# A change to a kernel

A Trainium2 kernel in Tile for eight cores. Each change is traced through the code before it is run; then its result is given, and at the end why.

## The inputs

From the reference program:

~~~python
kernel_name = 'mk_adj_resnorm_d1_adj_512_d124f0'
_drawn_inputs = setup_float32
def setup_float32(seed: int = 0):
    np.random.seed(seed)
    _w = jnp.asarray
    def _rec_inputs():
        import jax
        import jax.numpy as jnp
        _gk = jax.random.key(0)
        x = -0.0005963 + 1.001 * jax.random.normal(jax.random.fold_in(_gk, 1), (3327, 512), jnp.float32)
        _w = (1.0 + jnp.arange(3327, dtype=jnp.float32)) ** -0.5
        _w = _w / _w.mean()
        _pij = jnp.clip(0.00480914 * _w[:, None] * _w[None, :], 0.0, 1.0)
        _a = jax.random.uniform(jax.random.fold_in(_gk, 2), (3327, 3327)) < _pij
        _af = _a.astype(jnp.float32)
        adj = _af
        return x, adj
    x, adj = _rec_inputs()
    def _L0_gnn_setup():
        import jax, jax.numpy as jnp
        import numpy as np
        N = 6144
        D_IN = 512
        D_OUT = 512
        DENSITY = 0.005
        key = jax.random.key(0)
        ks = jax.random.split(key, 12)
        x = jax.random.normal(ks[0], (N, D_IN), dtype=jnp.float32)
        adj_a = (jax.random.uniform(ks[1], (N, N)) < DENSITY).astype(jnp.float32)
        adj_b = (jax.random.uniform(ks[2], (N, N)) < DENSITY).astype(jnp.float32)
        W_sa = jax.random.normal(ks[3], (D_IN, D_OUT), dtype=jnp.float32) * (1.414 / np.sqrt(D_IN + D_OUT))
        a_sa = jax.random.normal(ks[4], (1, 2 * D_OUT), dtype=jnp.float32) * (1.414 / np.sqrt(1 + 2 * D_OUT))
        stdv = 1.0 / np.sqrt(D_OUT)
        W_gcnb = jax.random.uniform(ks[5], (D_IN, D_OUT), minval=-stdv, maxval=stdv, dtype=jnp.float32)
        b_gcnb = jax.random.uniform(ks[6], (D_OUT,), minval=-stdv, maxval=stdv, dtype=jnp.float32)
        s = 1.0 / np.sqrt(2 * D_IN)
        Wa = jax.random.uniform(ks[7], (1, 2 * D_IN), minval=-s, maxval=s, dtype=jnp.float32)
        ba = jax.random.uniform(ks[8], (1,), minval=-s, maxval=s, dtype=jnp.float32)
        Wb = jax.random.uniform(ks[9], (1, 2 * D_IN), minval=-s, maxval=s, dtype=jnp.float32)
        bb = jax.random.uniform(ks[10], (1,), minval=-s, maxval=s, dtype=jnp.float32)
        return {'x': x, 'adj_a': adj_a, 'adj_b': adj_b, 'W_sa': W_sa, 'a_sa': a_sa, 'W_gcnb': W_gcnb, 'b_gcnb': b_gcnb, 'Wa': Wa, 'ba': ba, 'Wb': Wb, 'bb': bb}
    _L0_gnn_all = _L0_gnn_setup()
    _L0_gnn_in = {k: v for k, v in _L0_gnn_all.items() if k in ('W_sa', 'a_sa', 'W_gcnb', 'b_gcnb', 'Wa', 'ba', 'Wb', 'bb', )}
    del _L0_gnn_all
    return {
        "x": x,
        "adj": adj,
        "L0_gnn_W_sa": _L0_gnn_in["W_sa"],
        "L0_gnn_a_sa": _L0_gnn_in["a_sa"],
        "L0_gnn_W_gcnb": _L0_gnn_in["W_gcnb"],
        "L0_gnn_b_gcnb": _L0_gnn_in["b_gcnb"],
        "L0_gnn_Wa": _L0_gnn_in["Wa"],
        "L0_gnn_ba": _L0_gnn_in["ba"],
        "L0_gnn_Wb": _L0_gnn_in["Wb"],
        "L0_gnn_bb": _L0_gnn_in["bb"],
    }
def setup_float32(seed=0):
    import zlib
    import numpy as np
    out = dict(_drawn_inputs(seed))
    spreads = {}
    factors = {'L0_gnn_a_sa': 3.283, 'L0_gnn_b_gcnb': 21.63, 'L0_gnn_Wa': 3.196}
    for name, (base, spread) in spreads.items():
        noise = np.random.default_rng([zlib.crc32(name.encode()), seed]).standard_normal(out[name].shape)
        drawn = base * np.exp(spread * noise) if base else spread * noise
        out[name] = jnp.asarray(drawn.astype(out[name].dtype))
    for name, factor in factors.items():
        out[name] = (out[name] * factor).astype(out[name].dtype)
    return out
def setup_inputs():
    return {k: jnp.asarray(v).astype(jnp.bfloat16) for k, v in setup_float32(0).items()}
~~~

## The kernel

This version passes the check below.

~~~python
from contextlib import ExitStack
from concourse import bass, mybir
from concourse.expressions import smax, smin
N = 3327
D = 512
NB = 26
RI = 416
JG = 832
TILES = [(0, 128), (128, 128), (256, 96), (352, 64)]
XCH = [(0, 4), (4, 8), (8, 14), (14, 20), (20, 26)]
ACH = [(0, 8), (8, 16), (16, 26)]
F32 = mybir.dt.float32
BF = mybir.dt.bfloat16
I16 = mybir.dt.int16
AF = mybir.ActivationFunctionType
OP = mybir.AluOpType
ET = mybir.EngineType
def input_shard_spec():
    return {}
def kernel(tc, ins, outs):
    with ExitStack() as es:
        body(tc, ins, outs, es)
def body(tc, ins, outs, es):
    nc = tc.nc
    x, adj = ins["x"], ins["adj"]
    wsa, asa = ins["L0_gnn_W_sa"], ins["L0_gnn_a_sa"]
    wg, bg = ins["L0_gnn_W_gcnb"], ins["L0_gnn_b_gcnb"]
    Wa, ba, Wb, bb = ins["L0_gnn_Wa"], ins["L0_gnn_ba"], ins["L0_gnn_Wb"], ins["L0_gnn_bb"]
    out = outs[0]
    def jbase(a):
        return JG * a - (1 if a >= 1 else 0)
    big = es.enter_context(tc.sbuf_pool(name="big", bufs=1))
    wk = es.enter_context(tc.sbuf_pool(name="wk", bufs=2))
    sm = es.enter_context(tc.sbuf_pool(name="sm", bufs=1))
    ps_misc = es.enter_context(tc.psum_pool(name="ps_misc", bufs=2))
    ps_st = es.enter_context(tc.psum_pool(name="ps_st", bufs=2))
    ps_acc = es.enter_context(tc.psum_pool(name="ps_acc", bufs=1))
    es.enter_context(tc.manual_schedule(engines={ET.PE, ET.DVE, ET.Activation, ET.Pool, ET.SP}))
    xs = big.tile([128, NB, D], BF, name="xs")
    adjn = big.tile([128, 13, JG], BF, name="adjn")
    at = big.tile([128, NB, RI], BF, name="at")
    ex = big.tile([128, NB, RI], BF, name="ex")
    ws = big.tile([128, 4, D], BF, name="ws")
    wgs = big.tile([128, 4, D], BF, name="wgs")
    bg_b = sm.tile([128, D], BF, name="bg_b")
    wrow = sm.tile([24, 128], BF, name="wrow")
    gbias = sm.tile([128, 2], BF, name="gbias")
    ident_f = sm.tile([128, 128], F32, name="ident_f")
    ident = sm.tile([128, 128], BF, name="ident")
    ones_f = sm.tile([128, 1], F32, name="ones_f")
    acc = sm.tile([128, 2, RI], F32, name="acc")
    mhalf = sm.tile([128, 1], F32, name="mhalf")
    nc.gpsimd.memset(ident_f[:], 1.0)
    nc.gpsimd.affine_select(out=ident_f[:], in_=ident_f[:], compare_op=OP.is_equal, fill=0.0,
                            base=0, pattern=[[-1, 128]], channel_multiplier=1)
    nc.vector.tensor_copy(ident[:], ident_f[:])
    nc.gpsimd.memset(ones_f[:], 1.0)
    nc.gpsimd.memset(mhalf[:], -0.5)
    nc.scalar.dma_start(out=ws[:], in_=wsa[:, :].rearrange("(t p) o -> p t o", p=128))
    nc.scalar.dma_start(out=wrow[0:8, :], in_=asa[0, :].rearrange("(t p) -> t p", p=128))
    nc.scalar.dma_start(out=wrow[8:16, :], in_=Wa[0, :].rearrange("(t p) -> t p", p=128))
    nc.scalar.dma_start(out=wrow[16:24, :], in_=Wb[0, :].rearrange("(t p) -> t p", p=128))
    nc.scalar.preload_act_table(AF.Exp)
    def load_x(eng, c):
        b0, b1 = XCH[c]
        for a in range(4):
            r0 = jbase(a) + 32 * b0
            eng.dma_start(
                out=xs[32 * a:32 * a + 32, b0:b1, :],
                in_=x[r0:r0 + 32 * (b1 - b0), :].rearrange("(b c) d -> c b d", c=32))
    def load_adj(eng, c):
        b0, b1 = ACH[c]
        for a in range(4):
            c0 = jbase(a) + 32 * b0
            eng.dma_start(
                out=adjn[32 * a:32 * a + 32, :, 32 * b0:32 * b1],
                in_=adj[bass.ds(st, RI), c0:c0 + 32 * (b1 - b0)].rearrange("(g r) c -> r g c", r=32))
    pid = nc.sync.partition_id()
    st = nc.sync.snap(smax(smin(pid * RI - smin(pid >> 1, 1), 7 * RI - 1), 0), min_val=0, max_val=7 * RI - 1)
    xo = []
    for t, (i0, n) in enumerate(TILES):
        xt = sm.tile([128, D], BF, name=f"xo{t}")
        nc.sync.dma_start(out=xt[:n, :], in_=x[bass.ds(st + i0, n), :])
        xo.append(xt)
    load_adj(nc.sync, 0)
    load_x(nc.sync, 0)
    load_x(nc.sync, 1)
    load_adj(nc.sync, 1)
    load_x(nc.sync, 2)
    load_adj(nc.sync, 2)
    load_x(nc.sync, 3)
    load_x(nc.sync, 4)
    nc.sync.dma_start(out=wgs[:], in_=wg[:, :].rearrange("(t p) o -> p t o", p=128))
    nc.sync.dma_start(out=gbias[:, 0:1], in_=ba[None, :].partition_broadcast(128))
    nc.sync.dma_start(out=gbias[:, 1:2], in_=bb[None, :].partition_broadcast(128))
    nc.sync.dma_start(out=bg_b[:], in_=bg[None, :].partition_broadcast(128))
    aw = sm.tile([128, 24], BF, name="aw")
    wtt = sm.tile([128, 4, D], BF, name="wtt")
    pw = ps_misc.tile([128, 1024], BF, name="pm")
    nc.tensor.transpose(pw[:, :24], wrow[:, :], ident[:24, :24])
    nc.scalar.copy(aw[:], pw[:, :24])
    for q in range(2):
        pq = ps_st.tile([128, 2, D], BF, name="pst")
        for k in range(2):
            for dt in range(4):
                ot = 2 * q + k
                nc.tensor.transpose(pq[:, k, 128 * dt:128 * dt + 128], ws[:, dt, 128 * ot:128 * ot + 128], ident[:, :])
        if q == 0:
            nc.scalar.copy(wtt[:, 0:2, :], pq[:])
        else:
            nc.vector.tensor_copy(wtt[:, 2:4, :], pq[:])
    pv = ps_misc.tile([128, 4, 2], F32, name="pm")
    for dt in range(4):
        for ot in range(4):
            nc.tensor.matmul(pv[:, dt, :], wtt[:, ot, 128 * dt:128 * dt + 128], aw[:, ot:ot + 5:4],
                             start=(ot == 0), stop=(ot == 3))
    vf = sm.tile([128, 4, 2], F32, name="vf")
    vhl = sm.tile([128, 4, 2, 2], BF, name="vhl")
    nc.vector.tensor_copy(vf[:], pv[:])
    nc.vector.tensor_copy(vhl[:, :, :, 0], vf[:])
    nc.vector.tensor_tensor(vhl[:, :, :, 1], vf[:], vhl[:, :, :, 0], OP.subtract)
    psA = [ps_acc.tile([128, D], F32, name=f"psA{dt}") for dt in range(4)]
    def mm_a(b, dt):
        nc.tensor.matmul(psA[dt][:, :RI], xs[:, b, 128 * dt:128 * dt + 128], at[:, b, :],
                         start=(b == 0), stop=(b == NB - 1))
    def transpose_adj(b):
        nc.vector.transpose(
            at[:, b:b + 2, :].rearrange("p b (g r) -> p g b r", r=32),
            adjn[:, :, 32 * b:32 * b + 64].rearrange("p g (b r) -> p g b r", r=32))
    xT = sm.tile([128, 4, RI], BF, name="xT")
    for h in range(2):
        pt = ps_st.tile([128, 2, D], BF, name="pst")
        for k in range(2):
            dt = 2 * h + k
            for t, (i0, n) in enumerate(TILES):
                nc.tensor.transpose(pt[:, k, i0:i0 + n], xo[t][:n, 128 * dt:128 * dt + 128], ident[:n, :n])
        nc.scalar.copy(xT[:, 2 * h:2 * h + 2, :], pt[:, :, :RI])
    psr = ps_misc.tile([32, 13, 2], F32, name="pm")
    for q in range(13):
        for dt in range(4):
            nc.tensor.matmul(psr[:, q, :], xT[:, dt, 32 * q:32 * q + 32], vhl[:, dt, 1, :],
                             start=(dt == 0), stop=(dt == 3))
    srm = sm.tile([32, 13], F32, name="srm")
    srh = sm.tile([32, 13], F32, name="srh")
    nc.vector.tensor_copy(srh[:], psr[:, :, 0])
    nc.vector.tensor_tensor(srm[:], srh[:], psr[:, :, 1], OP.add)
    srg = sm.tile([32, 8, 13], F32, name="srg")
    with tc.collective(replica_groups=[list(range(8))], shared_outs=[srg[:]], sems=1) as cc:
        (recv,) = cc.sems
        inc = cc.remote_dma_broadcast_einops(srg[:], srm[:], remote_sem=recv, repeat="R p f -> S p R f")
        cc.wait_inc(recv, inc, acquire=[srg[:]])
    nc.vector.memset(adjn[32:64, :, 0:1], 0.0)
    for b in range(0, 8, 2):
        transpose_adj(b)
    for b in range(0, 2):
        for dt in range(4):
            mm_a(b, dt)
    psl = ps_misc.tile([128, D], F32, name="pm")
    for k in range(8):
        nc.tensor.matmul(psl[:, :RI], vhl[:, k // 2, 0, k % 2:k % 2 + 1].to_broadcast([128, 128]), xT[:, k // 2, :],
                         start=(k == 0), stop=(k == 7))
    slb = sm.tile([128, RI], F32, name="slb")
    nc.scalar.mul(slb[:], psl[:, :RI], 0.99)
    sr = sm.tile([128, NB], F32, name="sr")
    sr01 = sm.tile([128, NB], F32, name="sr01")
    sr99 = sm.tile([128, NB], F32, name="sr99")
    srm01 = sm.tile([128, NB], F32, name="srm01")
    for a in range(4):
        nc.scalar.copy(sr[32 * a:32 * a + 32, :].rearrange("p (h f) -> p h f", h=2), srg[:, 2 * a:2 * a + 2, :])
    nc.vector.tensor_scalar(sr01[:], sr[:], 0.01, None, OP.mult)
    nc.vector.tensor_scalar(sr99[:], sr[:], 0.99, None, OP.mult)
    nc.vector.tensor_scalar(srm01[:], sr[:], -0.01, None, OP.mult)
    y2 = sm.tile([128, 4, RI], BF, name="y2")
    def make_e(b0):
        tmp = wk.tile([128, 2, RI], F32, name="tmp")
        mk = wk.tile([128, 2, RI], I16, name="mk")
        b = b0 + 1
        nc.vector.tensor_scalar(tmp[:, 0, :], slb[:], sr[:, b0:b0 + 1], sr01[:, b0:b0 + 1], OP.add, OP.max)
        nc.scalar.activation(tmp[:, 1, :], slb[:], AF.Relu, bias=sr99[:, b:b + 1], scale=1.0)
        nc.scalar.activation(ex[:, b, :], tmp[:, 1, :], AF.Exp, bias=srm01[:, b:b + 1], scale=-1.0)
        nc.scalar.activation(ex[:, b0, :], tmp[:, 0, :], AF.Exp, scale=-1.0)
        nc.vector.tensor_scalar(mk[:], at[:, b0:b0 + 2, :], 0.0, -1.0, OP.not_equal, OP.mult)
        return mk
    def mask_e(b0, mk):
        e16 = ex[:, b0:b0 + 2, :].bitcast(I16)
        nc.vector.tensor_tensor(e16, e16, mk[:], OP.bitwise_and)
        if b0 == 0:
            nc.gpsimd.tensor_copy(acc[:], ex[:, b0:b0 + 2, :])
        else:
            nc.gpsimd.tensor_tensor(acc[:], acc[:], ex[:, b0:b0 + 2, :], OP.add)
    for b in range(2, 8):
        for dt in range(4):
            mm_a(b, dt)
    prev = None
    for k in range(13):
        mk = make_e(2 * k)
        if k < 9:
            transpose_adj(8 + 2 * k)
            if k < 7:
                for b in (8 + 2 * k, 9 + 2 * k):
                    for dt in range(4):
                        mm_a(b, dt)
            if k == 8:
                for dt in range(4):
                    for b in range(NB - 4, NB):
                        mm_a(b, dt)
        if prev is not None:
            mask_e(*prev)
        prev = (2 * k, mk)
        if k == 10:
            for dt in range(4):
                nc.scalar.copy(y2[:, dt, :], psA[dt][:, :RI])
    mask_e(*prev)
    half = sm.tile([128, 2], F32, name="half")
    nc.vector.tensor_scalar(half[:], gbias[:], 0.5, None, OP.mult)
    gates, bts, eps = [], [], []
    def stage_b(t):
        i0, n = TILES[t]
        pb = ps_st.tile([128, D], F32, name="pst")
        for dt in range(4):
            nc.tensor.matmul(pb[:n, :], y2[:, dt, i0:i0 + n], wgs[:, dt, :], start=(dt == 0), stop=(dt == 3))
        pg = ps_misc.tile([128, D], F32, name="pm")
        for dt in range(4):
            nc.tensor.matmul(pg[:n, 2:3], xT[:, dt, i0:i0 + n], vhl[:, dt, 0, 0:1], start=(dt == 0), stop=(dt == 3))
        for dt in range(4):
            nc.tensor.matmul(pg[:n, 0:2], xT[:, dt, i0:i0 + n], aw[:, 12 + dt:21 + dt:8], start=(dt == 0), stop=False)
        for dt in range(4):
            nc.tensor.matmul(pg[:n, 0:2], y2[:, dt, i0:i0 + n], aw[:, 8 + dt:17 + dt:8], start=False, stop=(dt == 3))
        g = sm.tile([128, 2], F32, name=f"g{t}")
        for q in range(2):
            nc.scalar.activation(g[:n, q:q + 1], pg[:n, q:q + 1], AF.Tanh, bias=half[:n, q:q + 1], scale=0.5)
        nc.vector.tensor_scalar(g[:n, :], g[:n, :], 0.5, 0.5, OP.mult, OP.add)
        ep = sm.tile([128, 1], F32, name=f"ep{t}")
        nc.scalar.activation(ep[:n, :], pg[:n, 2:3], AF.Exp, scale=0.01)
        bt = sm.tile([128, D], F32, name=f"bt{t}")
        nc.scalar.activation(bt[:n, :], pb[:n, :], AF.Copy, scale=g[:n, 1:2])
        nc.vector.scalar_tensor_tensor(bt[:n, :], bg_b[:n, :], g[:n, 1:2], bt[:n, :], OP.mult, OP.add)
        eps.append(ep)
        gates.append(g)
        bts.append(bt)
    everys = [sm.tile([n, 8, D], BF, name=f"every{t}") for t, (i0, n) in enumerate(TILES)]
    cc = es.enter_context(tc.collective(replica_groups=[list(range(8))], shared_outs=[e[:] for e in everys], sems=4))
    def stage_a(t, pe):
        i0, n = TILES[t]
        y1 = wk.tile([128, 4, 128], BF, name="y1")
        nc.vector.tensor_copy(y1[:, 0:2, :n], pe[:, 0:2, :])
        nc.scalar.copy(y1[:, 2:4, :n], pe[:, 2:4, :])
        pd = ps_misc.tile([128, D], F32, name="pm")
        for k in range(2):
            nc.tensor.matmul(pd[:n, 0:1], acc[:, k, i0:i0 + n], ones_f[:, 0:1], start=(k == 0), stop=(k == 1))
        sa = sm.tile([128, 1], F32, name=f"sa{t}")
        nc.vector.tensor_scalar(sa[:n, :], eps[t][:n, :], 1e-5, pd[:n, 0:1], OP.mult, OP.add)
        nc.vector.reciprocal(sa[:n, :], sa[:n, :])
        nc.vector.tensor_tensor(sa[:n, :], sa[:n, :], gates[t][:n, 0:1], OP.mult)
        pz = ps_st.tile([128, D], F32, name="pst")
        for dt in range(4):
            nc.tensor.matmul(pz[:n, :], y1[:, dt, :n], ws[:, dt, :], start=(dt == 0), stop=(dt == 3))
        z = wk.tile([128, D], F32, name="z")
        nc.vector.scalar_tensor_tensor(z[:n, :], pz[:n, :], sa[:n, :], bts[t][:n, :], OP.mult, OP.add)
        nc.scalar.activation(z[:n, :], z[:n, :], AF.Tanh, scale=0.5)
        y = wk.tile([128, D], F32, name="y")
        nc.vector.scalar_tensor_tensor(y[:n, :], z[:n, :], 0.5, xo[t][:n, :], OP.mult, OP.add)
        stt = sm.tile([128, 6], F32, name=f"st{t}")
        nc.vector.bn_stats(stt[:n, :], y[:n, :])
        mv = sm.tile([128, 2], F32, name=f"mv{t}")
        nc.vector.bn_aggr(mv[:n, :], stt[:n, :])
        rs = sm.tile([128, 1], F32, name=f"rs{t}")
        nc.vector.tensor_scalar(rs[:n, :], mv[:n, 1:2], 1e-5, None, OP.add)
        nc.gpsimd.tensor_tensor(rs[:n, :], rs[:n, :], mhalf[:n, :], OP.pow)
        res = sm.tile([n, D], BF, name=f"res{t}")
        nc.vector.tensor_scalar(res[:, :], y[:n, :], mv[:n, 0:1], rs[:n, :], OP.subtract, OP.mult)
        every = everys[t]
        inc = cc.remote_dma_broadcast_einops(every[:], res[:], remote_sem=cc.sems[t], repeat="R p f -> S p R f")
        cc.wait_inc(cc.sems[t], inc, acquire=[every[:]])
        nc.sync.dma_start(out=out[i0:i0 + n, :], in_=every[:, 0, :])
        nc.sync.dma_start(out=out[RI:2 * RI, :][i0:i0 + n, :], in_=every[:, 1, :])
        nc.sync.dma_start(out=out[2 * RI - 1:N, :].rearrange("(r q) d -> q r d", r=6)[i0:i0 + n],
                          in_=every[:, 2:8, :])
    for t in range(4):
        stage_b(t)
    pend = None
    for t, (i0, n) in enumerate(TILES):
        pe = ps_acc.tile([128, 4, n], F32, name=f"psA{t}")
        for b in range(NB):
            for dt in range(4):
                nc.tensor.matmul(pe[:, dt, :], xs[:, b, 128 * dt:128 * dt + 128], ex[:, b, i0:i0 + n],
                                 start=(b == 0 and dt == 0), stop=(b == NB - 1), skip_group_check=True)
            if t > 0 and b == 7:
                stage_a(*pend)
        pend = (t, pe)
    stage_a(*pend)
~~~

## The check

Each version is built for the chip and then run in the instruction-level simulator with its race detector on. The run must end, and the outputs must be finite and agree with the reference within bounds. A version can fail by a data race, a semaphore race, a deadlock, NaN or inf, wrong values, a read of memory that it has not written, or a refusal by the build. The simulator fills memory that was never written with NaN and refuses most reads of bytes that still belong to an earlier tile. Tile gives a tile its slot at its first write; tiles of one tag take their slots in the order in which the code first writes them, while other ready work may be reordered; a deadlock over slots is found when the kernel is built.

## Change 1, to the kernel above

~~~diff
--- before.py
+++ after.py
@@ -32,7 +32,7 @@
     big = es.enter_context(tc.sbuf_pool(name="big", bufs=1))
     wk = es.enter_context(tc.sbuf_pool(name="wk", bufs=2))
     sm = es.enter_context(tc.sbuf_pool(name="sm", bufs=1))
-    ps_misc = es.enter_context(tc.psum_pool(name="ps_misc", bufs=2))
+    ps_misc = es.enter_context(tc.psum_pool(name="ps_misc", bufs=1))
     ps_st = es.enter_context(tc.psum_pool(name="ps_st", bufs=2))
     ps_acc = es.enter_context(tc.psum_pool(name="ps_acc", bufs=1))
     es.enter_context(tc.manual_schedule(engines={ET.PE, ET.DVE, ET.Activation, ET.Pool, ET.SP}))
@@ -43,23 +43,20 @@
     ws = big.tile([128, 4, D], BF, name="ws")
     wgs = big.tile([128, 4, D], BF, name="wgs")
     bg_b = sm.tile([128, D], BF, name="bg_b")
-    wrow = sm.tile([24, 128], BF, name="wrow")
+    arow = sm.tile([8, 128], BF, name="arow")
+    wrow = sm.tile([16, 128], BF, name="wrow")
     gbias = sm.tile([128, 2], BF, name="gbias")
     ident_f = sm.tile([128, 128], F32, name="ident_f")
     ident = sm.tile([128, 128], BF, name="ident")
     ones_f = sm.tile([128, 1], F32, name="ones_f")
     acc = sm.tile([128, 2, RI], F32, name="acc")
-    mhalf = sm.tile([128, 1], F32, name="mhalf")
     nc.gpsimd.memset(ident_f[:], 1.0)
     nc.gpsimd.affine_select(out=ident_f[:], in_=ident_f[:], compare_op=OP.is_equal, fill=0.0,
                             base=0, pattern=[[-1, 128]], channel_multiplier=1)
     nc.vector.tensor_copy(ident[:], ident_f[:])
     nc.gpsimd.memset(ones_f[:], 1.0)
-    nc.gpsimd.memset(mhalf[:], -0.5)
     nc.scalar.dma_start(out=ws[:], in_=wsa[:, :].rearrange("(t p) o -> p t o", p=128))
-    nc.scalar.dma_start(out=wrow[0:8, :], in_=asa[0, :].rearrange("(t p) -> t p", p=128))
-    nc.scalar.dma_start(out=wrow[8:16, :], in_=Wa[0, :].rearrange("(t p) -> t p", p=128))
-    nc.scalar.dma_start(out=wrow[16:24, :], in_=Wb[0, :].rearrange("(t p) -> t p", p=128))
+    nc.scalar.dma_start(out=arow[:, :], in_=asa[0, :].rearrange("(t p) -> t p", p=128))
     nc.scalar.preload_act_table(AF.Exp)
     def load_x(eng, c):
         b0, b1 = XCH[c]
@@ -91,14 +88,21 @@
     load_x(nc.sync, 3)
     load_x(nc.sync, 4)
     nc.sync.dma_start(out=wgs[:], in_=wg[:, :].rearrange("(t p) o -> p t o", p=128))
+    nc.sync.dma_start(out=wrow[0:8, :], in_=Wa[0, :].rearrange("(t p) -> t p", p=128))
+    nc.sync.dma_start(out=wrow[8:16, :], in_=Wb[0, :].rearrange("(t p) -> t p", p=128))
     nc.sync.dma_start(out=gbias[:, 0:1], in_=ba[None, :].partition_broadcast(128))
     nc.sync.dma_start(out=gbias[:, 1:2], in_=bb[None, :].partition_broadcast(128))
     nc.sync.dma_start(out=bg_b[:], in_=bg[None, :].partition_broadcast(128))
-    aw = sm.tile([128, 24], BF, name="aw")
+    pwm = ps_misc.tile([128, 128], F32, name="pm")
+    for _ in range(36):
+        nc.tensor.matmul(pwm[:, :], ident[:, :], ident[:, :], start=True, stop=True)
+    av = sm.tile([128, 8], BF, name="av")
+    aw = sm.tile([128, 16], BF, name="aw")
     wtt = sm.tile([128, 4, D], BF, name="wtt")
+    xT = sm.tile([128, 4, RI], BF, name="xT")
     pw = ps_misc.tile([128, 1024], BF, name="pm")
-    nc.tensor.transpose(pw[:, :24], wrow[:, :], ident[:24, :24])
-    nc.scalar.copy(aw[:], pw[:, :24])
+    nc.tensor.transpose(pw[:, :8], arow[:, :], ident[:8, :8])
+    nc.scalar.copy(av[:], pw[:, :8])
     for q in range(2):
         pq = ps_st.tile([128, 2, D], BF, name="pst")
         for k in range(2):
@@ -109,10 +113,20 @@
             nc.scalar.copy(wtt[:, 0:2, :], pq[:])
         else:
             nc.vector.tensor_copy(wtt[:, 2:4, :], pq[:])
+    for h in range(2):
+        pt = ps_acc.tile([128, 2, D], BF, name=f"psA{h}")
+        for k in range(2):
+            dt = 2 * h + k
+            for t, (i0, n) in enumerate(TILES):
+                nc.tensor.transpose(pt[:, k, i0:i0 + n], xo[t][:n, 128 * dt:128 * dt + 128], ident[:n, :n])
+        if h == 0:
+            nc.scalar.copy(xT[:, 0:2, :], pt[:, :, :RI])
+        else:
+            nc.vector.tensor_copy(xT[:, 2:4, :], pt[:, :, :RI])
     pv = ps_misc.tile([128, 4, 2], F32, name="pm")
     for dt in range(4):
         for ot in range(4):
-            nc.tensor.matmul(pv[:, dt, :], wtt[:, ot, 128 * dt:128 * dt + 128], aw[:, ot:ot + 5:4],
+            nc.tensor.matmul(pv[:, dt, :], wtt[:, ot, 128 * dt:128 * dt + 128], av[:, ot:ot + 5:4],
                              start=(ot == 0), stop=(ot == 3))
     vf = sm.tile([128, 4, 2], F32, name="vf")
     vhl = sm.tile([128, 4, 2, 2], BF, name="vhl")
@@ -123,18 +137,13 @@
     def mm_a(b, dt):
         nc.tensor.matmul(psA[dt][:, :RI], xs[:, b, 128 * dt:128 * dt + 128], at[:, b, :],
                          start=(b == 0), stop=(b == NB - 1))
+    def mm_a4(b):
+        for dt in range(4):
+            mm_a(b, dt)
     def transpose_adj(b):
         nc.vector.transpose(
             at[:, b:b + 2, :].rearrange("p b (g r) -> p g b r", r=32),
             adjn[:, :, 32 * b:32 * b + 64].rearrange("p g (b r) -> p g b r", r=32))
-    xT = sm.tile([128, 4, RI], BF, name="xT")
-    for h in range(2):
-        pt = ps_st.tile([128, 2, D], BF, name="pst")
-        for k in range(2):
-            dt = 2 * h + k
-            for t, (i0, n) in enumerate(TILES):
-                nc.tensor.transpose(pt[:, k, i0:i0 + n], xo[t][:n, 128 * dt:128 * dt + 128], ident[:n, :n])
-        nc.scalar.copy(xT[:, 2 * h:2 * h + 2, :], pt[:, :, :RI])
     psr = ps_misc.tile([32, 13, 2], F32, name="pm")
     for q in range(13):
         for dt in range(4):
@@ -142,6 +151,8 @@
                              start=(dt == 0), stop=(dt == 3))
     srm = sm.tile([32, 13], F32, name="srm")
     srh = sm.tile([32, 13], F32, name="srh")
+    nc.vector.memset(adjn[32:64, :, 0:1], 0.0)
+    transpose_adj(0)
     nc.vector.tensor_copy(srh[:], psr[:, :, 0])
     nc.vector.tensor_tensor(srm[:], srh[:], psr[:, :, 1], OP.add)
     srg = sm.tile([32, 8, 13], F32, name="srg")
@@ -149,36 +160,38 @@
         (recv,) = cc.sems
         inc = cc.remote_dma_broadcast_einops(srg[:], srm[:], remote_sem=recv, repeat="R p f -> S p R f")
         cc.wait_inc(recv, inc, acquire=[srg[:]])
-    nc.vector.memset(adjn[32:64, :, 0:1], 0.0)
-    for b in range(0, 8, 2):
+    for b in range(2, 12, 2):
         transpose_adj(b)
-    for b in range(0, 2):
-        for dt in range(4):
-            mm_a(b, dt)
+    mm_a4(0)
+    mm_a4(1)
     psl = ps_misc.tile([128, D], F32, name="pm")
     for k in range(8):
         nc.tensor.matmul(psl[:, :RI], vhl[:, k // 2, 0, k % 2:k % 2 + 1].to_broadcast([128, 128]), xT[:, k // 2, :],
                          start=(k == 0), stop=(k == 7))
     slb = sm.tile([128, RI], F32, name="slb")
     nc.scalar.mul(slb[:], psl[:, :RI], 0.99)
+    for b in range(2, 12):
+        mm_a4(b)
     sr = sm.tile([128, NB], F32, name="sr")
     sr01 = sm.tile([128, NB], F32, name="sr01")
     sr99 = sm.tile([128, NB], F32, name="sr99")
     srm01 = sm.tile([128, NB], F32, name="srm01")
     for a in range(4):
         nc.scalar.copy(sr[32 * a:32 * a + 32, :].rearrange("p (h f) -> p h f", h=2), srg[:, 2 * a:2 * a + 2, :])
+    nc.vector.tensor_scalar(sr99[:], sr[:], 0.99, None, OP.mult)
     nc.vector.tensor_scalar(sr01[:], sr[:], 0.01, None, OP.mult)
-    nc.vector.tensor_scalar(sr99[:], sr[:], 0.99, None, OP.mult)
     nc.vector.tensor_scalar(srm01[:], sr[:], -0.01, None, OP.mult)
     y2 = sm.tile([128, 4, RI], BF, name="y2")
+    half = sm.tile([128, 2], F32, name="half")
+    gates, bts, eps = [], [], []
     def make_e(b0):
         tmp = wk.tile([128, 2, RI], F32, name="tmp")
         mk = wk.tile([128, 2, RI], I16, name="mk")
         b = b0 + 1
         nc.vector.tensor_scalar(tmp[:, 0, :], slb[:], sr[:, b0:b0 + 1], sr01[:, b0:b0 + 1], OP.add, OP.max)
         nc.scalar.activation(tmp[:, 1, :], slb[:], AF.Relu, bias=sr99[:, b:b + 1], scale=1.0)
+        nc.scalar.activation(ex[:, b0, :], tmp[:, 0, :], AF.Exp, scale=-1.0)
         nc.scalar.activation(ex[:, b, :], tmp[:, 1, :], AF.Exp, bias=srm01[:, b:b + 1], scale=-1.0)
-        nc.scalar.activation(ex[:, b0, :], tmp[:, 0, :], AF.Exp, scale=-1.0)
         nc.vector.tensor_scalar(mk[:], at[:, b0:b0 + 2, :], 0.0, -1.0, OP.not_equal, OP.mult)
         return mk
     def mask_e(b0, mk):
@@ -188,44 +201,26 @@
             nc.gpsimd.tensor_copy(acc[:], ex[:, b0:b0 + 2, :])
         else:
             nc.gpsimd.tensor_tensor(acc[:], acc[:], ex[:, b0:b0 + 2, :], OP.add)
-    for b in range(2, 8):
-        for dt in range(4):
-            mm_a(b, dt)
-    prev = None
-    for k in range(13):
-        mk = make_e(2 * k)
-        if k < 9:
-            transpose_adj(8 + 2 * k)
-            if k < 7:
-                for b in (8 + 2 * k, 9 + 2 * k):
-                    for dt in range(4):
-                        mm_a(b, dt)
-            if k == 8:
-                for dt in range(4):
-                    for b in range(NB - 4, NB):
-                        mm_a(b, dt)
-        if prev is not None:
-            mask_e(*prev)
-        prev = (2 * k, mk)
-        if k == 10:
-            for dt in range(4):
-                nc.scalar.copy(y2[:, dt, :], psA[dt][:, :RI])
-    mask_e(*prev)
-    half = sm.tile([128, 2], F32, name="half")
-    nc.vector.tensor_scalar(half[:], gbias[:], 0.5, None, OP.mult)
-    gates, bts, eps = [], [], []
-    def stage_b(t):
+    def mm_e(pe, b, i0, n):
+        for dt in range(4):
+            nc.tensor.matmul(pe[:, dt, :], xs[:, b, 128 * dt:128 * dt + 128], ex[:, b, i0:i0 + n],
+                             start=(b == 0 and dt == 0), stop=(b == NB - 1), skip_group_check=True)
+    pes = [ps_acc.tile([128, 4, TILES[0][1]], F32, name="psE")]
+    def stage_b_pe(t, pgall):
         i0, n = TILES[t]
         pb = ps_st.tile([128, D], F32, name="pst")
         for dt in range(4):
             nc.tensor.matmul(pb[:n, :], y2[:, dt, i0:i0 + n], wgs[:, dt, :], start=(dt == 0), stop=(dt == 3))
-        pg = ps_misc.tile([128, D], F32, name="pm")
+        pg = pgall[:, t, :]
         for dt in range(4):
             nc.tensor.matmul(pg[:n, 2:3], xT[:, dt, i0:i0 + n], vhl[:, dt, 0, 0:1], start=(dt == 0), stop=(dt == 3))
         for dt in range(4):
-            nc.tensor.matmul(pg[:n, 0:2], xT[:, dt, i0:i0 + n], aw[:, 12 + dt:21 + dt:8], start=(dt == 0), stop=False)
-        for dt in range(4):
-            nc.tensor.matmul(pg[:n, 0:2], y2[:, dt, i0:i0 + n], aw[:, 8 + dt:17 + dt:8], start=False, stop=(dt == 3))
+            nc.tensor.matmul(pg[:n, 0:2], xT[:, dt, i0:i0 + n], aw[:, 4 + dt:13 + dt:8], start=(dt == 0), stop=False)
+        for dt in range(4):
+            nc.tensor.matmul(pg[:n, 0:2], y2[:, dt, i0:i0 + n], aw[:, dt:9 + dt:8], start=False, stop=(dt == 3))
+        return pb, pg
+    def stage_b_post(t, pb, pg):
+        i0, n = TILES[t]
         g = sm.tile([128, 2], F32, name=f"g{t}")
         for q in range(2):
             nc.scalar.activation(g[:n, q:q + 1], pg[:n, q:q + 1], AF.Tanh, bias=half[:n, q:q + 1], scale=0.5)
@@ -238,6 +233,45 @@
         eps.append(ep)
         gates.append(g)
         bts.append(bt)
+    prev = None
+    sb = {}
+    for k in range(13):
+        mk = make_e(2 * k)
+        if k < 7:
+            transpose_adj(12 + 2 * k)
+            if k < 5:
+                mm_a4(12 + 2 * k)
+                mm_a4(13 + 2 * k)
+            if k == 6:
+                for dt in range(4):
+                    for b in range(NB - 4, NB):
+                        mm_a(b, dt)
+                paw = ps_misc.tile([128, 16], BF, name="pm")
+                nc.tensor.transpose(paw[:, :], wrow[:, :], ident[:16, :16])
+        if k == 8:
+            nc.scalar.copy(aw[:], paw[:])
+            nc.scalar.copy(y2[:, 0, :], psA[0][:, :RI])
+            nc.vector.tensor_copy(y2[:, 1, :], psA[1][:, :RI])
+        if k == 9:
+            nc.scalar.copy(y2[:, 2, :], psA[2][:, :RI])
+            nc.vector.tensor_copy(y2[:, 3, :], psA[3][:, :RI])
+            nc.vector.tensor_scalar(half[:], gbias[:], 0.5, None, OP.mult)
+        if prev is not None:
+            mask_e(*prev)
+        prev = (2 * k, mk)
+        if k >= 2:
+            for b in (2 * k - 4, 2 * k - 3):
+                mm_e(pes[0], b, *TILES[0])
+        if k == 9:
+            pgall = ps_acc.tile([128, 4, 4], F32, name="psA0")
+            sb[0] = stage_b_pe(0, pgall)
+        if k == 11:
+            sb[1] = stage_b_pe(1, pgall)
+    mask_e(*prev)
+    stage_b_post(0, *sb[0])
+    stage_b_post(1, *sb[1])
+    for b in range(22, 26):
+        mm_e(pes[0], b, *TILES[0])
     everys = [sm.tile([n, 8, D], BF, name=f"every{t}") for t, (i0, n) in enumerate(TILES)]
     cc = es.enter_context(tc.collective(replica_groups=[list(range(8))], shared_outs=[e[:] for e in everys], sems=4))
     def stage_a(t, pe):
@@ -265,8 +299,7 @@
         mv = sm.tile([128, 2], F32, name=f"mv{t}")
         nc.vector.bn_aggr(mv[:n, :], stt[:n, :])
         rs = sm.tile([128, 1], F32, name=f"rs{t}")
-        nc.vector.tensor_scalar(rs[:n, :], mv[:n, 1:2], 1e-5, None, OP.add)
-        nc.gpsimd.tensor_tensor(rs[:n, :], rs[:n, :], mhalf[:n, :], OP.pow)
+        nc.gpsimd.tensor_scalar(rs[:n, :], mv[:n, 1:2], 1e-5, -0.5, OP.add, OP.pow)
         res = sm.tile([n, D], BF, name=f"res{t}")
         nc.vector.tensor_scalar(res[:, :], y[:n, :], mv[:n, 0:1], rs[:n, :], OP.subtract, OP.mult)
         every = everys[t]
@@ -276,16 +309,18 @@
         nc.sync.dma_start(out=out[RI:2 * RI, :][i0:i0 + n, :], in_=every[:, 1, :])
         nc.sync.dma_start(out=out[2 * RI - 1:N, :].rearrange("(r q) d -> q r d", r=6)[i0:i0 + n],
                           in_=every[:, 2:8, :])
-    for t in range(4):
-        stage_b(t)
-    pend = None
+    pe = pes[0]
     for t, (i0, n) in enumerate(TILES):
+        if t == 0:
+            continue
+        prev_pe = pe
         pe = ps_acc.tile([128, 4, n], F32, name=f"psA{t}")
         for b in range(NB):
-            for dt in range(4):
-                nc.tensor.matmul(pe[:, dt, :], xs[:, b, 128 * dt:128 * dt + 128], ex[:, b, i0:i0 + n],
-                                 start=(b == 0 and dt == 0), stop=(b == NB - 1), skip_group_check=True)
-            if t > 0 and b == 7:
-                stage_a(*pend)
-        pend = (t, pe)
-    stage_a(*pend)
+            mm_e(pe, b, i0, n)
+            if t == 1 and b in (2, 6):
+                u = 2 if b == 2 else 3
+                sb[u] = stage_b_pe(u, pgall)
+                stage_b_post(u, *sb[u])
+            if b == (9 if t == 1 else 5):
+                stage_a(t - 1, prev_pe)
+    stage_a(3, pe)
~~~

### Trace

**1. The diff, in order.**
- `ps_misc` goes from `bufs=2` to `bufs=1`, so tag `pm` has one bank.
- `wrow` [24,128] splits into `arow` [8,128] and `wrow` [16,128]. `mhalf` goes. The Wa and Wb loads move to the SP queue.
- `pwm` is new: 36 identity matmuls into tag `pm`, never read.
- `aw` splits into `av` [128,8] and `aw` [128,16].
- The xT transposes move ahead of `pv` and use tags `psA0` and `psA1`. DVE copies the second half.
- The memset of `adjn` and `transpose_adj(0)` move ahead of `srh`. Transposes 2..10 and `mm_a4(0..11)` come before the loop.
- `sr99` and `sr01` swap, as do the two Exp activations.
- `half` and the lists move. `stage_b` splits into `stage_b_pe` and `stage_b_post`. New PSUM tiles are `psE`, `pgall` (tag `psA0`) and `paw` (tag `pm`).
- The main loop adds `mm_e` for tile 0, y2 copies at k=8 and 9, and stage B at k=9 and 11.
- `rs` becomes one GpSimd `tensor_scalar` with add, then pow.
- The tail loop runs t=1..3, with stage B 2 and 3 inside t=1.

**2. PSUM space.** `pm` takes 1 bank, `pst` 2, and `psA0..3` plus `psE` 5. The sum is 8, exactly the eight banks that the Trainium skill's PSUM page gives. The largest tiles are [128,2,512] BF and [128,4,128] F32, each 2048 bytes, one bank. It fits with nothing left over.

**3. One `pm` slot: can PE block for ever?** The first writes are pwm, pw, pv, psr, psl, paw, then pd four times.
- pwm has only PE accesses, so its release depends on PE matmuls already issued.
- pw is read by `nc.scalar.copy(av[:], pw[:, :8])`. That needs only the arow transpose.
- pv waits for that read and for both wtt copies. It is then read by `tensor_copy(vf[:], pv[:])`.
- psr is read by DVE into srh and srm, after the memset and `transpose_adj(0)`, which wait only for adjn chunk 0. That load is issued early on SP and depends on no compute.
- psl waits for srm and is read by `nc.scalar.mul(slb[:], psl...)`.
- paw is written at k=6 and read by ScalarE at k=8. Between them PE needs no `pm` tile.
- Each pd is read by the `sa` instruction before the next stage_a.

Every reader stands ahead of the next writer and needs nothing from it. There is no cycle.

**4. The reused `psA` tags.** pt0 and pt1 are the first writers of psA0 and psA1. Their readers are the ScalarE copy into `xT[:, 0:2, :]` and the DVE copy into `xT[:, 2:4, :]`. Neither needs psA, so `mm_a(0, 0)` gets its slot. Columns 0..415 of pt are covered by 128+128+96+64 = 416, exactly the `:RI` read.

At k=8 ScalarE reads psA[0] and DVE psA[1]; at k=9 they read psA[2] and psA[3]. These are different banks. pgall's first write at k=9 comes after the k=8 copy, so psA0 can be free. The tail tiles on psA1, psA2 and psA3 follow the corresponding y2 copies.

**5. Coverage of `at` and psA.** Before the loop, transposes 0,2,...,10 fill b=0..11 and mm_a4 uses 0..11. In the loop k=0 fills 12,13 and consumes them; k=4 consumes 20,21; k=5 fills 22,23; k=6 fills 24,25 and then runs 22..25. Every b is accumulated once, start at 0 and last at 25. `make_e` at k reads `at` blocks 2k and 2k+1, filled earlier. The duplicate column is zeroed before `transpose_adj(0)`, its only consumer.

**6. Does mm_e read unmasked ex?** At k=2 it reads b=0,1. Mask (0) ran at k=1, when `prev` was block 0. At k=7 it reads 10,11, masked at k=6. At k=12 it reads 20,21, masked at k=11. After the loop `mask_e(*prev)` covers 24,25, while 22,23 were masked inside k=12. `for b in range(22, 26)` then completes 0..25. The RAW dependences through ex are tracked. The first matmul, b=0 dt=0, clears psE's bits; dt=1..3 then overwrite and later trips add.

**7. pgall: four groups in one bank.** Does a start flag destroy another tile's sums? The PSUM page says `first_mm` clears bits over the bank and keeps data. For t=0 the column 2 group ends with `stop=(dt == 3)` before the 0:2 group starts. That group finishes with the y2 matmuls before t=1 starts at k=11. No partial sum is open across a clear, and no matmul returns to an old group.

Could PE collide with ScalarE in this bank? `stage_b_post(0)` and `(1)` stand after both PE halves, and `stage_b_pe(2)` stands after those reads. The accesses are to one tile, and Tile serializes two engines on one bank, so PE waits.

**8. `pst` slots.** pq0, pq1, pb0, pb1, pb2, pb3, pz0 and so on alternate. pb0 and pb1 may both stay live until the posts after the loop. In that interval PE needs no third pst tile: only mm_e runs. pb2 waits for post 0, pb3 for post 1, and pz0 at t=1, b=9 for post 2. All those posts precede their waiting writer.

**9. Weight columns.** Wa chunks are now columns 0..7 and Wb 8..15. `4+dt:13+dt:8` gives 4+dt and 12+dt; at dt=3 it gives 7 and 15. `dt:9+dt:8` gives dt and 8+dt. These are the old 12+dt, 20+dt and 8+dt, 16+dt, each less 8. `av[:, ot:ot+5:4]` ends at 3 and 7. `aw` is written at k=8 and first read at k=9; `half` and all y2 parts are written before their readers.

**10. GpSimd `tensor_scalar`.** Operands mv and rs are in SBUF, so the ban on GpSimd touching PSUM is not hit. The result (var + 1e-5)^-0.5 equals the former pair, with positive base. The Trainium skill does not say whether pow is taken as a second scalar op here; the former line used the same pow on the same engine in `tensor_tensor`.

**11. Lists, waits and space.** `gates`, `bts` and `eps` fill in order 0,1,2,3; stage_a(0) runs at b=9, after posts 2 and 3 at b=2 and 6. `prev_pe` is psE for t=1 and the previous tile afterwards. Four semaphores serve t=0..3 once each. Removed blocks carried no explicit wait. The SBUF change is some hundreds of bytes, a small growth.

**12. Weighing.** No fault was followed to a failure. The riskiest new access is pgall in one bank between PE and ScalarE, closed by the finished groups and by `stage_b_post(1, *sb[1])` standing before `stage_b_pe(2)`. What remains open is the builder's acceptance of the GpSimd pow form. The forecast is a pass.

Verdict before the run: it passes the check (chance of passing: 86 in 100).

### Result

The version was refused by the build.

~~~text
AssertionError: tensor_scalar on nc.gpsimd: op0=add and op1=pow must each be one of bypass, add, subtract, mult, max, min, is_equal, is_gt, is_ge, is_le, is_lt, the Pool engine's TENSOR_SCALAR op set (neuron-cc: NCC_IXCG966 "Instruction engine check failed (Pool)"; a bit-vector op pair is a Vector-engine-only form there, NCC_IBIR766). not_equal and the bit-vector ops run on nc.vector.tensor_scalar; divide, pow, mod and abs_max on neither engine's tensor_scalar
~~~

## Trying a fix

Step 10 left this open: it noted that pow had been used only through `tensor_tensor` and asked whether the second scalar op takes it. The message answers no: op0=add is in the Pool set, op1=pow is not, and `nc.vector.tensor_scalar` refuses pow too. A repair needs the former `mhalf` pair back.

~~~diff
--- before.py
+++ after.py
@@ -51,4 +51,5 @@
     ones_f = sm.tile([128, 1], F32, name="ones_f")
     acc = sm.tile([128, 2, RI], F32, name="acc")
+    mhalf = sm.tile([128, 1], F32, name="mhalf")
     nc.gpsimd.memset(ident_f[:], 1.0)
     nc.gpsimd.affine_select(out=ident_f[:], in_=ident_f[:], compare_op=OP.is_equal, fill=0.0,
@@ -56,4 +57,5 @@
     nc.vector.tensor_copy(ident[:], ident_f[:])
     nc.gpsimd.memset(ones_f[:], 1.0)
+    nc.gpsimd.memset(mhalf[:], -0.5)
     nc.scalar.dma_start(out=ws[:], in_=wsa[:, :].rearrange("(t p) o -> p t o", p=128))
     nc.scalar.dma_start(out=arow[:, :], in_=asa[0, :].rearrange("(t p) -> t p", p=128))
@@ -300,5 +302,6 @@
         nc.vector.bn_aggr(mv[:n, :], stt[:n, :])
         rs = sm.tile([128, 1], F32, name=f"rs{t}")
-        nc.gpsimd.tensor_scalar(rs[:n, :], mv[:n, 1:2], 1e-5, -0.5, OP.add, OP.pow)
+        nc.vector.tensor_scalar(rs[:n, :], mv[:n, 1:2], 1e-5, None, OP.add)
+        nc.gpsimd.tensor_tensor(rs[:n, :], rs[:n, :], mhalf[:n, :], OP.pow)
         res = sm.tile([n, D], BF, name=f"res{t}")
         nc.vector.tensor_scalar(res[:, :], y[:n, :], mv[:n, 0:1], rs[:n, :], OP.subtract, OP.mult)
~~~

The add on VectorE and the pow in GpSimd `tensor_tensor` are the forms that the passing kernel used, and no other `tensor_scalar` carries pow. `mhalf` adds one [128, 1] F32 tile. The refusal came before scheduling could finish, so a slot deadlock over the single `pm` bank or a full PSUM could still show. The banks sum to 1 + 2 + 5 = 8, and every `pm` reader precedes the next writer, so a pass is likely. Chance of passing: 85 in 100.

The patched version passed the check.

The run confirms that the build accepts the restored pair and that the rest of the change passes the check; the patched version was not run on a chip. The patch cures the fault. It gives up the fused add and pow and the removal of `mhalf`. "A repair needs the former `mhalf` pair back" is too strong: the fused pow has to go, but another legal route to the same value would also serve.

## Why change 1 failed

The rule that decides the case comes from the message: each engine's `tensor_scalar` has its own set of ops, and both of its ops are tested against that set. Before the change, add stood alone in a Vector `tensor_scalar`, and pow stood in a GpSimd `tensor_tensor` with `mhalf` as its exponent operand. That is a different instruction, and the build accepts pow there.

On a chip. The build refuses this version, so no program exists and nothing reaches a chip.

The trace in hindsight. Step 10 looked at the right line but did not settle it. It checked that `mv` and `rs` lie in SBUF and that the arithmetic is equal, then leaned on "the former line used the same pow on the same engine in `tensor_tensor`". That does not carry legality from one instruction to another. Step 12 named the acceptance of the pow form as open, yet ranked `pgall` as the riskiest new access and forecast a pass at 86.

The printed code gave a warning: the old kernel spent a constant tile, a memset and a second instruction on a power with a constant exponent, and split off the add to the Vector engine.

The deciding parts of steps 2, 3, 7 and 9 hold: the eight banks, the order of the `pm` tiles, the groups in `pgall` and the weight columns. The patched version passed with those lines unchanged.

To carry over. When a change fuses two instructions into one, or moves an op from `tensor_tensor` to `tensor_scalar`, check each op code against the op set of that instruction on that engine; acceptance in another instruction on the same engine does not carry over.
